# Row-tail initialisation, PSUM bank layout for gates and chunk transposes, and the form of the waits on the Pool and Vector queues

A Trainium2 kernel in raw Bass, reviewed for correctness before it was run.

## The reference

~~~python
import numpy as np
import jax
import jax.numpy as jnp
def _softmax(x, axis=-1):
    return jax.nn.softmax(x, axis=axis)
def _gelu(x):
    return jax.nn.gelu(x, approximate=True)
def _silu(x):
    return jax.nn.silu(x)
def _sigmoid(x):
    return jax.nn.sigmoid(x)
def _layernorm(x, axis=-1, eps=1e-05):
    m = jnp.mean(x, axis=axis, keepdims=True)
    v = jnp.var(x, axis=axis, keepdims=True)
    return (x - m) / jnp.sqrt(v + eps)
def _scatter_add(tgt, idx, src, axis=0):
    return tgt.at[idx].add(src)
def _segment_sum(src, seg, n):
    return jax.ops.segment_sum(src, seg, n)
kernel_name = 'mk_adj_ffn_d1_adj_r2_c822c0'
def setup_inputs(seed: int=0):
    np.random.seed(seed)
    _w = jnp.asarray
    def _rec_inputs():
        import jax
        import jax.numpy as jnp
        _gk = jax.random.key(seed)
        x = 7.22e-05 + 1 * jax.random.normal(jax.random.fold_in(_gk, 1), (128, 128, 128), jnp.float32)
        _a = jax.random.bernoulli(jax.random.fold_in(_gk, 2), 0.0625, (128, 128, 128))
        _a = jnp.logical_or(_a, jnp.swapaxes(_a, -1, -2))
        _a = jnp.logical_or(_a, jnp.eye(128, dtype=bool))
        _af = _a.astype(jnp.float32)
        _af = _af * jax.random.uniform(jax.random.fold_in(_gk, 3), (128, 128, 128), jnp.float32, 0.05, 1)
        adj = _af
        return (x, adj)
    x, adj = _rec_inputs()
    def _L0_gnn_setup():
        import jax, jax.numpy as jnp
        import numpy as np
        B, K, H = (32, 512, 128)
        LN_EPS = 1e-05
        def layer_norm(x, gamma, beta):
            mu = jnp.mean(x, axis=-1, keepdims=True)
            var = jnp.mean(jnp.square(x - mu), axis=-1, keepdims=True)
            return (x - mu) * jax.lax.rsqrt(var + LN_EPS) * gamma + beta
        key = jax.random.key(seed)
        k1, k2, k3, k4 = jax.random.split(key, 4)
        x = jax.random.normal(k1, (B, K, H), dtype=jnp.float32)
        adj = jax.random.uniform(k2, (B, K, K), dtype=jnp.float32)
        s = 1.0 / np.sqrt(H)
        W_rel = jax.random.normal(k3, (H, H), dtype=jnp.float32) * s
        b_rel = jnp.zeros((H,), dtype=jnp.float32)
        W_root = jax.random.normal(k4, (H, H), dtype=jnp.float32) * s
        ln_gamma = jnp.ones((H,), dtype=jnp.float32)
        ln_beta = jnp.zeros((H,), dtype=jnp.float32)
        return {'x': x, 'adj': adj, 'W_rel': W_rel, 'b_rel': b_rel, 'W_root': W_root, 'ln_gamma': ln_gamma, 'ln_beta': ln_beta}
    _L0_gnn_all = _L0_gnn_setup()
    _L0_gnn_in = {k: v for k, v in _L0_gnn_all.items() if k in ('W_rel', 'b_rel', 'W_root', 'ln_gamma', 'ln_beta')}
    del _L0_gnn_all
    def _L0_ffn_setup():
        import jax, jax.numpy as jnp
        import numpy as np
        B, S, D, E, H, K = (4, 2048, 128, 8, 256, 2)
        key = jax.random.key(seed)
        ks = jax.random.split(key, 6)
        x = jax.random.normal(ks[0], (B, S, D), jnp.float32)
        Wg = jax.random.normal(ks[1], (D, E), jnp.float32) * 0.02
        bg = jnp.zeros((E,), jnp.float32)
        W1 = jax.random.normal(ks[2], (E, D, H), jnp.float32) * 0.02
        b1 = jnp.zeros((E, H), jnp.float32)
        W2 = jax.random.normal(ks[3], (E, H, D), jnp.float32) * 0.02
        b2 = jnp.zeros((E, D), jnp.float32)
        return {'x': x, 'Wg': Wg, 'bg': bg, 'W1': W1, 'b1': b1, 'W2': W2, 'b2': b2}
    _L0_ffn_all = _L0_ffn_setup()
    _L0_ffn_in = {k: v for k, v in _L0_ffn_all.items() if k in ('Wg', 'bg', 'W1', 'b1', 'W2', 'b2')}
    del _L0_ffn_all
    return {'x': x, 'adj': adj, 'L0_gnn_W_rel': _L0_gnn_in['W_rel'], 'L0_gnn_b_rel': _L0_gnn_in['b_rel'], 'L0_gnn_W_root': _L0_gnn_in['W_root'], 'L0_gnn_ln_gamma': _L0_gnn_in['ln_gamma'], 'L0_gnn_ln_beta': _L0_gnn_in['ln_beta'], 'L0_ffn_Wg': _L0_ffn_in['Wg'], 'L0_ffn_bg': _L0_ffn_in['bg'], 'L0_ffn_W1': _L0_ffn_in['W1'], 'L0_ffn_b1': _L0_ffn_in['b1'], 'L0_ffn_W2': _L0_ffn_in['W2'], 'L0_ffn_b2': _L0_ffn_in['b2']}
def reference(x, adj, L0_gnn_W_rel, L0_gnn_b_rel, L0_gnn_W_root, L0_gnn_ln_gamma, L0_gnn_ln_beta, L0_ffn_Wg, L0_ffn_bg, L0_ffn_W1, L0_ffn_b1, L0_ffn_W2, L0_ffn_b2):
    import jax
    import jax.numpy as jnp
    def _L0_gnn_ref(x, adj, W_rel, b_rel, W_root, ln_gamma, ln_beta):
        import jax, jax.numpy as jnp
        import numpy as np
        B, K, H = (32, 512, 128)
        LN_EPS = 1e-05
        def layer_norm(x, gamma, beta):
            mu = jnp.mean(x, axis=-1, keepdims=True)
            var = jnp.mean(jnp.square(x - mu), axis=-1, keepdims=True)
            return (x - mu) * jax.lax.rsqrt(var + LN_EPS) * gamma + beta
        h = layer_norm(x, ln_gamma, ln_beta)
        agg = jnp.einsum('bij,bjh->bih', adj, h)
        conv = jnp.einsum('bkh,ho->bko', agg, W_rel) + b_rel + jnp.einsum('bkh,ho->bko', h, W_root)
        return x + jax.nn.relu(conv)
    def _L0_ffn_ref(x, Wg, bg, W1, b1, W2, b2):
        import jax, jax.numpy as jnp
        import numpy as np
        B, S, D, E, H, K = (4, 2048, 128, 8, 256, 2)
        Bv, Sv, Dv = x.shape
        gate_scores = x @ Wg + bg
        _, idx = jax.lax.top_k(gate_scores, K)
        mask = jax.nn.one_hot(idx, E, dtype=x.dtype).sum(axis=-2)
        xf = x.reshape(-1, Dv)
        mf = mask.reshape(-1, E)
        h = jax.nn.gelu(jnp.einsum('td,edh->teh', xf, W1) + b1[None], approximate=False)
        y = jnp.einsum('teh,ehd->ted', h, W2) + b2[None]
        out = jnp.einsum('ted,te->td', y, mf)
        return out.reshape(Bv, Sv, Dv)
    x = x + _L0_gnn_ref(_layernorm(x, axis=-1), adj, L0_gnn_W_rel, L0_gnn_b_rel, L0_gnn_W_root, L0_gnn_ln_gamma, L0_gnn_ln_beta)
    x = x + _L0_ffn_ref(_layernorm(x, axis=-1), L0_ffn_Wg, L0_ffn_bg, L0_ffn_W1, L0_ffn_b1, L0_ffn_W2, L0_ffn_b2)
    return x
_drawn_inputs = setup_inputs
def setup_inputs(seed=0):
    import zlib
    import numpy as np
    out = dict(_drawn_inputs(seed))
    spreads = {'L0_gnn_b_rel': (0.0, 0.299),
     'L0_gnn_ln_gamma': (1.0, 0.2),
     'L0_gnn_ln_beta': (0.0, 0.1),
     'L0_ffn_bg': (0.0, 0.1),
     'L0_ffn_b1': (0.0, 0.8),
     'L0_ffn_b2': (0.0, 0.1)}
    factors = {'L0_ffn_W1': 2.962}
    for name, (base, spread) in spreads.items():
        noise = np.random.default_rng([zlib.crc32(name.encode()), seed]).standard_normal(out[name].shape)
        drawn = base * np.exp(spread * noise) if base else spread * noise
        out[name] = jnp.asarray(drawn.astype(out[name].dtype))
    for name, factor in factors.items():
        out[name] = (out[name] * factor).astype(out[name].dtype)
    return out
~~~

## The kernel before

This version read memory that it had not written, or went out of bounds:

~~~text
RuntimeError: Attempt to read data for sbuf tensor row (id: 38) accessed memory that's partially uninitialized
~~~

~~~python
from contextlib import ExitStack
import numpy as np
import concourse.bass as bass
from concourse import mybir
F32 = mybir.dt.float32
BF16 = mybir.dt.bfloat16
U32 = mybir.dt.uint32
I32 = mybir.dt.int32
ALU = mybir.AluOpType
ACT = mybir.ActivationFunctionType
AX = mybir.AxisListType
P = 128
GRAPHS = 128
TOKENS = GRAPHS * P
UB = 4
UNITS = GRAPHS // UB
DEEP = 4
QUADS = UNITS // DEEP
E = 8
HID = 256
HT = HID // P
EPS = 1e-5
PAIRS = [(a, b) for a in range(E) for b in range(a + 1, E)]
NG = len(PAIRS)
C = 256
CJ = C // P
REGION = C + TOKENS
CHUNKS = (TOKENS - NG) // C + NG
CHUNKS += -CHUNKS % DEEP
CQUADS = CHUNKS // DEEP
ROW = 132
ID, MEAN, RSTD = P, P + 1, P + 2
PACK = HID + HT * P + HT
BIG = 1e38
T_IDENT = 0
T_TRI = T_IDENT + P
T_W = T_TRI + P
T_CODE = T_W + E
T_BASE = T_CODE + NG
T_VALS = T_BASE + NG
T_CHUNK = T_VALS + 4 * NG
T_COLS = T_CHUNK + 1
def constants():
    t = np.zeros((P, T_COLS), np.float32)
    t[:, T_IDENT:T_IDENT + P] = np.eye(P)
    t[:, T_TRI:T_TRI + P] = np.triu(np.ones((P, P)), 1)
    t[:, T_W:T_W + E] = E - np.arange(E)
    t[:, T_CODE:T_CODE + NG] = [(E - a) * E + (E - b) for a, b in PAIRS]
    t[:, T_BASE:T_BASE + NG] = [g * REGION + C for g in range(NG)]
    t[:, T_VALS + NG:T_VALS + 2 * NG] = [a for a, b in PAIRS]
    t[:, T_VALS + 2 * NG:T_VALS + 3 * NG] = [b for a, b in PAIRS]
    t[:, T_VALS + 3 * NG:T_VALS + 4 * NG] = np.arange(NG)
    t[:, T_CHUNK] = np.arange(P)
    ids = (np.arange(P)[:, None] + P * np.arange(GRAPHS)[None, :]).astype(np.uint32)
    pad = np.zeros((P, CJ * ROW), np.uint32)
    pad[:, ID::ROW] = TOKENS
    return t, ids, pad
def back(k, q, d):
    return (k, q - d) if q >= d else (k - 1, q - d + DEEP)
def exists(k, q, d, n):
    return not isinstance(k, int) or 0 <= DEEP * k + q - d < n
def count(engine, value):
    return value if isinstance(value, int) else engine.snap(value)
def build(nc, x, adj, W_rel, b_rel, W_root, gamma, beta, Wg, bg, W1, b1, W2, b2, table, ids, pad, out):
    rows_dram = nc.dram_tensor("rows_by_group", [NG * REGION, ROW], F32, kind="Internal").ap()
    with ExitStack() as ctx:
        def sb(name, shape, dt=F32):
            return ctx.enter_context(nc.sbuf_tensor(name, shape, dt))
        def sem(name):
            return ctx.enter_context(nc.semaphore(name))
        def sems(name, n):
            return [sem(f"{name}{i}") for i in range(n)]
        tab = sb("tab", [P, T_COLS])
        ident = tab[:, T_IDENT:T_IDENT + P]
        tok_ids = sb("tok_ids", [P, GRAPHS], U32)
        pad_rows = sb("pad_rows", [P, CJ * ROW], U32)
        tri = sb("tri", [P, P], BF16)
        tri_rest = sb("tri_rest", [P, P], BF16)
        ones = sb("ones", [P, P], BF16)
        ones_row = sb("ones_row", [1, P])
        base_row = sb("base_row", [1, UB, NG])
        w_rel = sb("w_rel", [P, P])
        w_root = sb("w_root", [P, P])
        brel_row = sb("brel_row", [1, UB * P])
        gam = sb("gam", [P, 1])
        bet = sb("bet", [P, 1])
        wg = sb("wg", [P, E])
        bgb = sb("bgb", [P, E])
        experts = sb("experts", [P, E, PACK])
        b2b = sb("b2b", [P, E, P])
        b2_pair = sb("b2_pair", [P, NG, P])
        xin = sb("xin", [P, DEEP, UB, P])
        ain = sb("ain", [P, DEEP, UB, P])
        st1 = sb("st1", [P, 2, UB, 6])
        mv1 = sb("mv1", [P, 2, UB, 2])
        var1 = sb("var1", [P, 2, 2, UB])
        std1 = sb("std1", [P, 2, 2, UB])
        rs1 = sb("rs1", [P, 2, 2, UB])
        xr_scale = sb("xr_scale", [P, 2, UB])
        xr_bias = sb("xr_bias", [P, 2, UB])
        z = sb("z", [P, 2, UB, P])
        hT = sb("hT", [P, 2, UB, P])
        aT = sb("aT", [P, 2, UB, P])
        pr = sb("pr", [P, 2, UB, P])
        xr = sb("xr", [P, 2, UB, P])
        row = sb("row", [P, DEEP, UB, ROW])
        row_u = row[:, :, :, :].bitcast(U32)
        st2 = sb("st2", [P, 2, UB, 6])
        mv2 = sb("mv2", [P, 2, UB, 2])
        var2 = sb("var2", [P, 2, UB])
        std2 = sb("std2", [P, 2, UB])
        xn = sb("xn", [P, 2, UB, P])
        xnT = sb("xnT", [P, 2, UB, P])
        g1 = sb("g1", [P, UB, E])
        g2 = sb("g2", [P, UB, E])
        eq = sb("eq", [P, UB, E])
        eqw = sb("eqw", [P, UB, E])
        m1 = sb("m1", [P, UB])
        m2 = sb("m2", [P, UB])
        w1 = sb("w1", [P, UB])
        w2 = sb("w2", [P, UB])
        wx = sb("wx", [P, UB])
        wn = sb("wn", [P, UB])
        code = sb("code", [P, UB])
        onehot = sb("onehot", [P, 2, UB, NG], BF16)
        rank_m = sb("rank_m", [P, UB, NG])
        pos = sb("pos", [P, DEEP, UB], U32)
        cnt = sb("cnt", [P, NG])
        cnt_up = sb("cnt_up", [P, NG], I32)
        nch_i = sb("nch_i", [P, NG], I32)
        nch = sb("nch", [P, NG])
        zero_g = sb("zero_g", [P, NG])
        c_end = sb("c_end", [P, NG])
        c_beg = sb("c_beg", [P, NG])
        in_beg = sb("in_beg", [P, NG])
        in_end = sb("in_end", [P, NG])
        in_g = sb("in_g", [P, NG])
        at = sb("at", [P, NG])
        last_at = sb("last_at", [P, NG])
        near = sb("near", [P, NG])
        picked = sb("picked", [P, 4, NG])
        chunk_cols = sb("chunk_cols", [P, 4], I32)
        chunk_tab = sb("chunk_tab", [1, CHUNKS * 4], I32)
        rows = sb("rows", [P, DEEP, CJ, ROW])
        rows_u = rows[:, :, :, :].bitcast(U32)
        wbuf = sb("wbuf", [P, DEEP, 2, PACK])
        xs = sb("xs", [P, 2, CJ, P])
        xsT = sb("xsT", [P, 2, C])
        xb = sb("xb", [P, DEEP, CJ, P])
        gT = sb("gT", [P, 2, 2, HT, C])
        ob = sb("ob", [P, DEEP, CJ, P])
        bank = [ctx.enter_context(nc.psum_tensor(f"bank{i}", [P, 512], F32)) for i in range(8)]
        def four(b):
            return b[:, :].rearrange("p (b c) -> p b c", b=UB)
        ps_z, ps_a, ps_p, ps_x = four(bank[0]), four(bank[1]), four(bank[2]), four(bank[5])
        ps_c = [four(bank[3]), four(bank[4])]
        ps_g = bank[6][:, 0:2 * UB * E].rearrange("p (t b e) -> p t b e", t=2, b=UB)
        ps_r = bank[7][:, 0:UB * NG].rearrange("p (b g) -> p b g", b=UB)
        ps_xs = bank[0][:, :].rearrange("p (t c) -> p t c", t=2)
        ps_h = [[bank[1 + 2 * t + s][:, :].rearrange("p (k c) -> p k c", k=HT) for s in range(2)] for t in range(2)]
        ps_y = [bank[5 + t][:, 0:C].rearrange("p (j c) -> p j c", j=CJ) for t in range(2)]
        s_tab = sem("tables_in")
        s_small = sem("small_weights_in")
        s_exp = sem("experts_in")
        s_pad = sem("padding_rows_out")
        s_ready = sem("constants_built")
        s_setup = sem("setup_step")
        s_b2 = sem("b2_pairs_built")
        s_x = sems("x_in", DEEP)
        s_adj = sems("adj_in", DEEP)
        s_ln1 = sem("ln1_step")
        s_var1 = sem("var1_ready")
        s_std1 = sem("std1_ready")
        s_coef = sem("residual_coefs_ready")
        s_z = sem("z_ready")
        s_psz = sem("zT_in_psum")
        s_psa = sem("adjT_in_psum")
        s_hT = sem("hT_ready")
        s_aT = sem("adjT_ready")
        s_psp = sem("h_wrel_in_psum")
        s_pr = sem("h_wrel_ready")
        s_conv = sem("conv_in_psum")
        s_xr = sem("residual_ready")
        s_x1 = sem("x1_ready")
        s_ln2 = sem("ln2_step")
        s_var2 = sem("var2_ready")
        s_std2 = sem("std2_ready")
        s_rstd = sem("rstd2_ready")
        s_xn = sem("xn_ready")
        s_psx = sem("xnT_in_psum")
        s_xnT = sem("xnT_ready")
        s_gate = sem("gates_in_psum")
        s_gread = sem("gates_read")
        s_top = sem("top2_step")
        s_hot = sem("onehot_ready")
        s_rank = sem("ranks_in_psum")
        s_rread = sem("ranks_read")
        s_cnt = sem("counts_in_psum")
        s_pos = sem("positions_ready")
        s_rid = sem("row_ids_ready")
        s_scat = sems("rows_scattered", DEEP)
        s_tb = sem("chunk_table_step")
        s_tbd = sem("chunk_table_ready")
        s_tbm = sem("chunk_table_in_row")
        s_rows = sems("rows_in", DEEP)
        s_w = sem("weights_copied")
        s_xs = sem("chunk_normed")
        s_xb = sem("chunk_residual_ready")
        s_psxs = sem("chunk_xT_in_psum")
        s_xsT = sem("chunk_xT_ready")
        s_h = sem("hidden_in_psum")
        s_gel = sem("gelu_ready")
        s_y = sem("y_in_psum")
        s_ob = sem("out_rows_ready")
        s_out = sems("out_rows_scattered", DEEP)
        SMALL = 8
        block = ctx.enter_context(nc.Block())
        @block.sync
        def _(sp):
            sp.dma_start(tab[:, :], table).then_inc(s_tab, 16)
            def load(k, q, back_exists):
                if back_exists:
                    sp.wait_ge(s_xr, DEEP * (k - 1) + q + 1)
                    sp.wait_ge(s_z, DEEP * (k - 1) + q + 1)
                sp.dma_start(xin[:, q], x[bass.ds(UB * DEEP * k + UB * q, UB)].rearrange("b p c -> p b c"))\
                    .then_inc(s_x[q], 16)
                if back_exists:
                    sp.wait_ge(s_psa, DEEP * (k - 1) + q + 1)
                sp.dma_start(ain[:, q], adj[bass.ds(UB * DEEP * k + UB * q, UB)].rearrange("b p c -> p b c"))\
                    .then_inc(s_adj[q], 16)
            for q in range(DEEP):
                load(0, q, False)
            with sp.Fori(1, QUADS) as k:
                for q in range(DEEP):
                    load(k, q, True)
            sp.wait_ge(s_tbd, 1)
            sp.dma_start(chunk_tab[0:1, :].rearrange("o (c v) -> o c v", v=4), chunk_cols[0:CHUNKS, :])\
                .then_inc(s_tbm, 16)
            sp.wait_ge(s_tbm, 16)
            sp.wait_ge(s_pad, 16)
            for q in range(DEEP):
                sp.wait_ge(s_scat[q], 16 * UB * QUADS)
            def load_rows(k, q, back_exists):
                if back_exists:
                    sp.wait_ge(s_out[q], 16 * CJ * k)
                first = sp.value_load(chunk_tab[0:1, bass.ds(4 * (DEEP * k + q), 1)], min_val=0,
                                      max_val=NG * REGION - C)
                sp.dma_start(rows[:, q], rows_dram[bass.ds(first, C)].rearrange("(p j) c -> p j c", j=CJ))\
                    .then_inc(s_rows[q], 16)
            for q in range(DEEP):
                load_rows(0, q, False)
            with sp.Fori(1, CQUADS) as k:
                for q in range(DEEP):
                    load_rows(k, q, True)
            for q in range(DEEP):
                sp.wait_ge(s_out[q], 16 * CJ * CQUADS)
        @block.gpsimd
        def _(pool):
            pool.memset(ones[:, :], 1.0).then_inc(s_ready, 1)
            pool.memset(ones_row[:, :], 1.0).then_inc(s_ready, 1)
            pool.memset(zero_g[:, :], 0.0).then_inc(s_ready, 1)
            pool.wait_ge(s_small, 16 * SMALL)
            def scatter(k, q, back_exists):
                units_in = count(pool, DEEP * k + q + 1)
                scattered = count(pool, 16 * UB * k)
                pool.wait_ge(s_small, 16 * SMALL)
                if back_exists:
                    pool.wait_ge(s_scat[q], scattered)
                pool.tensor_copy(row_u[:, q, :, ID], tok_ids[:, bass.ds(UB * DEEP * k + UB * q, UB)])\
                    .then_inc(s_rid, 1)
                pool.wait_ge(s_small, 16 * SMALL)
                pool.wait_ge(s_rid, units_in)
                pool.wait_ge(s_rstd, units_in)
                pool.wait_ge(s_pos, units_in)
                for b in range(UB):
                    pool.indirect_dma_start(rows_dram, bass.IndirectOffsetOnAxis(ap=pos[:, q, b:b + 1], axis=0),
                                            row[:, q, b], None).then_inc(s_scat[q], 16)
            for q in range(DEEP):
                scatter(0, q, False)
            with pool.Fori(1, QUADS) as k:
                for q in range(DEEP):
                    scatter(k, q, True)
            def scatter_out(k, q):
                chunks_in = count(pool, DEEP * k + q + 1)
                pool.wait_ge(s_small, 16 * SMALL)
                pool.wait_ge(s_ob, chunks_in)
                for j in range(CJ):
                    pool.indirect_dma_start(out, bass.IndirectOffsetOnAxis(ap=rows_u[:, q, j, ID:ID + 1], axis=0),
                                            ob[:, q, j], None, bounds_check=TOKENS - 1, oob_is_err=False)\
                        .then_inc(s_out[q], 16)
            with pool.Fori(0, CQUADS) as k:
                for q in range(DEEP):
                    scatter_out(k, q)
        @block.scalar
        def _(act):
            act.dma_start(pad_rows[:, :], pad).then_inc(s_small, 16)
            act.dma_start(tok_ids[:, :], ids).then_inc(s_small, 16)
            act.dma_start(w_rel[:, :], W_rel).then_inc(s_small, 16)
            act.dma_start(w_root[:, :], W_root).then_inc(s_small, 16)
            act.dma_start(brel_row[0:1, :].rearrange("o (b c) -> o b c", b=UB),
                          b_rel[None, None, :].to_broadcast([1, UB, P])).then_inc(s_small, 16)
            act.dma_start(gam[:, :], gamma[:, None]).then_inc(s_small, 16)
            act.dma_start(bet[:, :], beta[:, None]).then_inc(s_small, 16)
            act.dma_start(wg[:, :], Wg).then_inc(s_small, 16)
            act.dma_start(bgb[:, :], bg[None, :].to_broadcast([P, E])).then_inc(s_exp, 16)
            act.dma_start(experts[:, :, 0:HID], W1.rearrange("e d h -> d e h")).then_inc(s_exp, 16)
            for k in range(HT):
                act.dma_start(experts[:, :, HID + k * P:HID + (k + 1) * P],
                              W2[:, k * P:(k + 1) * P, :].rearrange("e h d -> h e d")).then_inc(s_exp, 16)
                act.dma_start(experts[:, :, HID + HT * P + k], b1[:, k * P:(k + 1) * P].rearrange("e h -> h e"),
                              allow_slow_non_contiguous=True).then_inc(s_exp, 16)
            act.dma_start(b2b[:, :, :], b2[None, :, :].to_broadcast([P, E, P])).then_inc(s_exp, 16)
            act.wait_ge(s_small, 16 * SMALL)
            act.dma_start(rows_dram.bitcast(U32).rearrange("(g r) c -> g r c", g=NG)[:, 0:C, :]
                          .rearrange("g (p j) c -> p g (j c)", j=CJ),
                          pad_rows[:, None, :].to_broadcast([P, NG, CJ * ROW])).then_inc(s_pad, 16)
            def first(k, q):
                n, t = DEEP * k + q, q % 2
                act.wait_ge(s_psa, n + 1)
                if exists(k, q, 2, UNITS):
                    act.wait_ge(s_conv, n - 1)
                act.activation(aT[:, t], ps_a, ACT.Copy).then_inc(s_aT, 1)
                act.wait_ge(s_var1, n + 1)
                act.activation(std1[:, t], var1[:, t], ACT.Sqrt).then_inc(s_std1, 1)
                act.wait_ge(s_psz, n + 1)
                act.activation(hT[:, t], ps_z, ACT.Identity, bias=bet[:, :], scale=gam[:, :]).then_inc(s_hT, 1)
                act.wait_ge(s_coef, n + 1)
                if exists(k, q, 2, UNITS):
                    act.wait_ge(s_x1, n - 1)
                for b in range(UB):
                    last = act.activation(xr[:, t, b], xin[:, q, b], ACT.Identity, bias=xr_bias[:, t, b:b + 1],
                                          scale=xr_scale[:, t, b:b + 1])
                last.then_inc(s_xr, 1)
                act.wait_ge(s_psp, n + 1)
                act.activation(pr[:, t], ps_p, ACT.Copy).then_inc(s_pr, 1)
            def second(k, q):
                n, t = DEEP * k + q, q % 2
                act.wait_ge(s_var2, n + 1)
                act.activation(std2[:, t], var2[:, t], ACT.Sqrt).then_inc(s_std2, 1)
                act.wait_ge(s_psx, n + 1)
                if exists(k, q, 2, UNITS):
                    act.wait_ge(s_gate, n - 1)
                act.activation(xnT[:, t], ps_x, ACT.Copy).then_inc(s_xnT, 1)
            def slots(k):
                for q in range(DEEP):
                    if exists(k, q, 0, UNITS):
                        first(k, q)
                    if exists(k, q, 1, UNITS):
                        second(*back(k, q, 1))
            slots(0)
            with act.Fori(1, QUADS) as k:
                slots(k)
            slots(QUADS)
            def chunk_xT(k, q):
                n, t = DEEP * k + q, q % 2
                act.wait_ge(s_psxs, n + 1)
                if exists(k, q, 2, CHUNKS):
                    act.wait_ge(s_h, n - 1)
                act.activation(xsT[:, t], ps_xs[:, t], ACT.Copy).then_inc(s_xsT, 1)
            def gelus(k, q):
                n, t = DEEP * k + q, q % 2
                act.wait_ge(s_w, n + 1)
                act.wait_ge(s_h, n + 1)
                if exists(k, q, 2, CHUNKS):
                    act.wait_ge(s_y, n - 1)
                for s in range(2):
                    for h in range(HT):
                        last = act.activation(gT[:, t, s, h], ps_h[t][s][:, h], ACT.Gelu,
                                              bias=wbuf[:, q, s, HID + HT * P + h:HID + HT * P + h + 1])
                last.then_inc(s_gel, 1)
            def chunk_slots(k):
                for q in range(DEEP):
                    chunk_xT(k, q)
                    if exists(k, q, 1, CHUNKS):
                        gelus(*back(k, q, 1))
            chunk_slots(0)
            with act.Fori(1, CQUADS) as k:
                chunk_slots(k)
            gelus(*back(CQUADS, 0, 1))
        @block.vector
        def _(dve):
            dve.wait_ge(s_tab, 16)
            dve.wait_ge(s_ready, 3)
            dve.tensor_copy(tri[:, :], tab[:, T_TRI:T_TRI + P]).then_inc(s_setup, 1)
            dve.tensor_scalar(tri_rest[:, :], tab[:, T_TRI:T_TRI + P], -1.0, 1.0, ALU.mult, ALU.add)\
                .then_inc(s_setup, 1)
            dve.tensor_copy(base_row[:, :, :], tab[0:1, None, T_BASE:T_BASE + NG].to_broadcast([1, UB, NG]))\
                .then_inc(s_setup, 1)
            def ln1_stats(k, q):
                n, t = DEEP * k + q, q % 2
                dve.wait_ge(s_x[q], 16 * k + 16)
                for b in range(UB):
                    last = dve.bn_stats(st1[:, t, b], xin[:, q, b])
                last.then_inc(s_ln1, 1)
                in_stats = count(dve, 3 * n + 1)
                dve.wait_ge(s_tab, 16)
                dve.wait_ge(s_ln1, in_stats)
                for b in range(UB):
                    last = dve.bn_aggr(mv1[:, t, b], st1[:, t, b])
                last.then_inc(s_ln1, 1)
                dve.wait_ge(s_ln1, 3 * n + 2)
                dve.tensor_scalar(var1[:, t, 0], mv1[:, t, :, 1], EPS, None, ALU.add)
                dve.tensor_scalar(var1[:, t, 1], mv1[:, t, :, 1], 1.0 + EPS, EPS * EPS, ALU.mult, ALU.add)\
                    .then_inc(s_var1, 1)
            def ln1_apply(k, q):
                n, t = DEEP * k + q, q % 2
                dve.wait_ge(s_std1, n + 1)
                dve.reciprocal(rs1[:, t], std1[:, t]).then_inc(s_ln1, 1)
                dve.wait_ge(s_ln1, 3 * n + 3)
                dve.tensor_scalar(xr_scale[:, t], rs1[:, t, 0], 1.0, None, ALU.add)
                dve.scalar_tensor_tensor(xr_bias[:, t], mv1[:, t, :, 0], -1.0, rs1[:, t, 0], ALU.mult, ALU.mult)\
                    .then_inc(s_coef, 1)
                if exists(k, q, 2, UNITS):
                    dve.wait_ge(s_psz, n - 1)
                for b in range(UB):
                    last = dve.tensor_scalar(z[:, t, b], xin[:, q, b], mv1[:, t, b, 0:1], rs1[:, t, 1, b:b + 1],
                                             ALU.subtract, ALU.mult)
                last.then_inc(s_z, 1)
            def x1_stats(k, q):
                n, t = DEEP * k + q, q % 2
                dve.wait_ge(s_conv, n + 1)
                dve.wait_ge(s_xr, n + 1)
                if exists(k, q, DEEP, UNITS):
                    dve.wait_ge(s_scat[q], 16 * UB * k)
                dve.scalar_tensor_tensor(row[:, q, :, 0:P], ps_c[t], 0.0, xr[:, t], ALU.max, ALU.add)\
                    .then_inc(s_x1, 1)
                dve.wait_ge(s_x1, n + 1)
                for b in range(UB):
                    last = dve.bn_stats(st2[:, t, b], row[:, q, b, 0:P])
                last.then_inc(s_ln2, 1)
                in_stats = count(dve, 2 * n + 1)
                dve.wait_ge(s_tab, 16)
                dve.wait_ge(s_ln2, in_stats)
                for b in range(UB):
                    last = dve.bn_aggr(mv2[:, t, b], st2[:, t, b])
                last.then_inc(s_ln2, 1)
                dve.wait_ge(s_ln2, 2 * n + 2)
                dve.tensor_scalar(var2[:, t], mv2[:, t, :, 1], EPS, None, ALU.add).then_inc(s_var2, 1)
                dve.tensor_copy(row[:, q, :, MEAN], mv2[:, t, :, 0])
            def x1_norm(k, q):
                n, t = DEEP * k + q, q % 2
                dve.wait_ge(s_std2, n + 1)
                dve.reciprocal(row[:, q, :, RSTD], std2[:, t]).then_inc(s_rstd, 1)
                dve.wait_ge(s_rstd, n + 1)
                if exists(k, q, 2, UNITS):
                    dve.wait_ge(s_psx, n - 1)
                for b in range(UB):
                    last = dve.tensor_scalar(xn[:, t, b], row[:, q, b, 0:P], row[:, q, b, MEAN:MEAN + 1],
                                             row[:, q, b, RSTD:RSTD + 1], ALU.subtract, ALU.mult)
                last.then_inc(s_xn, 1)
            w_bc = tab[:, None, T_W:T_W + E].to_broadcast([P, UB, E])
            def top2(k, q):
                n, t = DEEP * k + q, q % 2
                STEPS = 12
                def step(i, ins):
                    ins.then_inc(s_top, 1)
                    dve.wait_ge(s_top, STEPS * n + i)
                def per_graph(v):
                    return v[:, :, None].to_broadcast([P, UB, E])
                dve.wait_ge(s_gate, n + 1)
                dve.tensor_tensor(g1[:, :, :], ps_g[:, t], bgb[:, None, :].to_broadcast([P, UB, E]), ALU.add)\
                    .then_inc(s_gread, 1)
                dve.wait_ge(s_gread, n + 1)
                step(1, dve.tensor_reduce(m1[:, :], g1[:, :, :], AX.X, ALU.max))
                step(2, dve.tensor_tensor(eq[:, :, :], g1[:, :, :], per_graph(m1), ALU.is_equal))
                step(3, dve.tensor_tensor(eqw[:, :, :], eq[:, :, :], w_bc, ALU.mult))
                step(4, dve.tensor_reduce(w1[:, :], eqw[:, :, :], AX.X, ALU.max))
                step(5, dve.tensor_tensor(eq[:, :, :], w_bc, per_graph(w1), ALU.is_equal))
                step(6, dve.scalar_tensor_tensor(g2[:, :, :], eq[:, :, :], -BIG, g1[:, :, :], ALU.mult, ALU.add))
                step(7, dve.tensor_reduce(m2[:, :], g2[:, :, :], AX.X, ALU.max))
                step(8, dve.tensor_tensor(eq[:, :, :], g2[:, :, :], per_graph(m2), ALU.is_equal))
                step(9, dve.tensor_tensor(eqw[:, :, :], eq[:, :, :], w_bc, ALU.mult))
                step(10, dve.tensor_reduce(w2[:, :], eqw[:, :, :], AX.X, ALU.max))
                dve.tensor_tensor(wx[:, :], w1[:, :], w2[:, :], ALU.max)
                step(11, dve.tensor_tensor(wn[:, :], w1[:, :], w2[:, :], ALU.min))
                step(12, dve.scalar_tensor_tensor(code[:, :], wx[:, :], float(E), wn[:, :], ALU.mult, ALU.add))
                if exists(k, q, 2, UNITS):
                    dve.wait_ge(s_cnt, n - 1)
                dve.tensor_tensor(onehot[:, t], tab[:, None, T_CODE:T_CODE + NG].to_broadcast([P, UB, NG]),
                                  code[:, :, None].to_broadcast([P, UB, NG]), ALU.is_equal).then_inc(s_hot, 1)
            def positions(k, q):
                n, t = DEEP * k + q, q % 2
                dve.wait_ge(s_rank, n + 1)
                dve.tensor_tensor(rank_m[:, :, :], ps_r, onehot[:, t], ALU.mult).then_inc(s_rread, 1)
                dve.wait_ge(s_rread, n + 1)
                with nc.allow_low_precision(reason="whole numbers below 2^24, summed in float32"):
                    dve.tensor_reduce(pos[:, q], rank_m[:, :, :], AX.X, ALU.add).then_inc(s_pos, 1)
            def slots(k):
                for q in range(DEEP):
                    if exists(k, q, 0, UNITS):
                        ln1_stats(k, q)
                    if exists(k, q, 2, UNITS):
                        top2(*back(k, q, 2))
                    if exists(k, q, 0, UNITS):
                        ln1_apply(k, q)
                    if exists(k, q, 1, UNITS):
                        x1_stats(*back(k, q, 1))
                    if exists(k, q, 2, UNITS):
                        positions(*back(k, q, 2))
                    if exists(k, q, 1, UNITS):
                        x1_norm(*back(k, q, 1))
            dve.wait_ge(s_exp, 16 * (3 + 2 * HT))
            g = 0
            for a in range(E - 1):
                n = E - 1 - a
                last = dve.tensor_tensor(b2_pair[:, g:g + n], b2b[:, a:a + 1].to_broadcast([P, n, P]),
                                         b2b[:, a + 1:E], ALU.add)
                g += n
            last.then_inc(s_b2, 1)
            slots(0)
            with dve.Fori(1, QUADS) as k:
                slots(k)
            slots(QUADS)
            STEPS = 0
            def step(ins):
                nonlocal STEPS
                STEPS += 1
                ins.then_inc(s_tb, 1)
                dve.wait_ge(s_tb, STEPS)
            base = tab[:, T_BASE:T_BASE + NG]
            chunk = tab[:, T_CHUNK:T_CHUNK + 1]
            vals = tab[:, T_VALS:T_VALS + 4 * NG].rearrange("p (v g) -> p v g", v=4)
            dve.wait_ge(s_cnt, UNITS)
            step(dve.tensor_tensor(cnt[:, :], ps_r[:, 0], base, ALU.subtract))
            step(dve.tensor_scalar(cnt_up[:, :], cnt[:, :], float(C - 1), None, ALU.add))
            step(dve.tensor_scalar(nch_i[:, :], cnt_up[:, :], C.bit_length() - 1, None, ALU.logical_shift_right))
            step(dve.tensor_copy(nch[:, :], nch_i[:, :]))
            step(dve.tensor_tensor_scan(c_end[:, :], nch[:, :], zero_g[:, :], 0.0, ALU.add, ALU.add))
            step(dve.tensor_tensor(c_beg[:, :], c_end[:, :], nch[:, :], ALU.subtract))
            dve.tensor_scalar(in_beg[:, :], c_beg[:, :], chunk, None, ALU.is_le)
            dve.tensor_scalar(in_end[:, :], c_end[:, :], chunk, None, ALU.is_gt)
            dve.tensor_scalar(at[:, :], c_beg[:, :], chunk, -float(C), ALU.subtract, ALU.mult)
            step(dve.tensor_scalar(last_at[:, :], cnt[:, :], -float(C), None, ALU.add))
            dve.tensor_tensor(in_g[:, :], in_beg[:, :], in_end[:, :], ALU.mult)
            step(dve.tensor_tensor(near[:, :], at[:, :], last_at[:, :], ALU.min))
            step(dve.tensor_tensor(vals[:, 0], near[:, :], base, ALU.add))
            step(dve.tensor_tensor(picked[:, :, :], vals, in_g[:, None, :].to_broadcast([P, 4, NG]), ALU.mult))
            with nc.allow_low_precision(reason="whole numbers below 2^24, summed in float32"):
                dve.tensor_reduce(chunk_cols[:, :], picked[:, :, :], AX.X, ALU.add).then_inc(s_tbd, 1)
            dve.wait_ge(s_tbm, 16)
            def value(n, v, top):
                return dve.value_load(chunk_tab[0:1, bass.ds(4 * n + v, 1)], min_val=0, max_val=top)
            def prepare(k, q):
                n, t = DEEP * k + q, q % 2
                if exists(k, q, DEEP, CHUNKS):
                    dve.wait_ge(s_y, n + 1 - DEEP)
                for s in range(2):
                    e = value(n, 1 + s, E - 1)
                    last = dve.tensor_copy(wbuf[:, q, s], experts[:, bass.ds(e, 1)].rearrange("p o c -> p (o c)"))
                last.then_inc(s_w, 1)
                dve.wait_ge(s_rows[q], 16 * k + 16)
                if exists(k, q, 2, CHUNKS):
                    dve.wait_ge(s_psxs, n - 1)
                for j in range(CJ):
                    last = dve.tensor_scalar(xs[:, t, j], rows[:, q, j, 0:P], rows[:, q, j, MEAN:MEAN + 1],
                                             rows[:, q, j, RSTD:RSTD + 1], ALU.subtract, ALU.mult)
                last.then_inc(s_xs, 1)
                g = value(n, 3, NG - 1)
                dve.tensor_tensor(xb[:, q], rows[:, q, :, 0:P],
                                  b2_pair[:, bass.ds(g, 1)].to_broadcast([P, CJ, P]), ALU.add).then_inc(s_xb, 1)
            def finish(k, q):
                n, t = DEEP * k + q, q % 2
                dve.wait_ge(s_y, n + 1)
                if exists(k, q, DEEP, CHUNKS):
                    dve.wait_ge(s_out[q], 16 * CJ * k)
                dve.wait_ge(s_xb, n + 1)
                dve.tensor_tensor(ob[:, q], ps_y[t], xb[:, q], ALU.add).then_inc(s_ob, 1)
            def chunk_slots(k):
                for q in range(DEEP):
                    if exists(k, q, 0, CHUNKS):
                        prepare(k, q)
                    if exists(k, q, 3, CHUNKS):
                        finish(*back(k, q, 3))
            chunk_slots(0)
            with dve.Fori(1, CQUADS) as k:
                chunk_slots(k)
            chunk_slots(CQUADS)
        @block.tensor
        def _(pe):
            def transposes(k, q):
                n, t = DEEP * k + q, q % 2
                pe.wait_ge(s_adj[q], 16 * k + 16)
                if exists(k, q, 1, UNITS):
                    pe.wait_ge(s_aT, n)
                for b in range(UB):
                    last = pe.transpose(ps_a[:, b], ain[:, q, b], ident)
                last.then_inc(s_psa, 1)
                pe.wait_ge(s_z, n + 1)
                if exists(k, q, 1, UNITS):
                    pe.wait_ge(s_hT, n)
                for b in range(UB):
                    last = pe.transpose(ps_z[:, b], z[:, t, b], ident)
                last.then_inc(s_psz, 1)
            def gnn(k, q):
                n, t = DEEP * k + q, q % 2
                if exists(k, q, 2, UNITS):
                    pe.wait_ge(s_x1, n - 1)
                pe.matmul(ps_c[t], ones_row[:, :], brel_row[:, :], start=True, stop=False,
                          skip_group_check=True)
                pe.wait_ge(s_hT, n + 1)
                if exists(k, q, 1, UNITS):
                    pe.wait_ge(s_pr, n)
                for b in range(UB):
                    last = pe.matmul(ps_p[:, b], hT[:, t, b], w_rel[:, :], start=True, stop=True)
                last.then_inc(s_psp, 1)
                for b in range(UB):
                    pe.matmul(ps_c[t][:, b], hT[:, t, b], w_root[:, :], start=False, stop=False,
                              skip_group_check=True)
                pe.wait_ge(s_aT, n + 1)
                pe.wait_ge(s_pr, n + 1)
                for b in range(UB):
                    last = pe.matmul(ps_c[t][:, b], aT[:, t, b], pr[:, t, b], start=False, stop=b == UB - 1,
                                     skip_group_check=True)
                last.then_inc(s_conv, 1)
            def gates(k, q):
                n, t = DEEP * k + q, q % 2
                pe.wait_ge(s_xn, n + 1)
                if exists(k, q, 1, UNITS):
                    pe.wait_ge(s_xnT, n)
                for b in range(UB):
                    last = pe.transpose(ps_x[:, b], xn[:, t, b], ident)
                last.then_inc(s_psx, 1)
                pe.wait_ge(s_xnT, n + 1)
                if exists(k, q, 2, UNITS):
                    pe.wait_ge(s_gread, n - 1)
                for b in range(UB):
                    last = pe.matmul(ps_g[:, t, b], xnT[:, t, b], wg[:, :], start=True, stop=True)
                last.then_inc(s_gate, 1)
            def ranks(k, q):
                n, t = DEEP * k + q, q % 2
                pe.wait_ge(s_hot, n + 1)
                last = pe.matmul(ps_r, tri[:, :], onehot[:, t], start=False, stop=False, skip_group_check=True)
                for b in range(UB - 1):
                    m = UB - 1 - b
                    last = pe.matmul(ps_r[:, b + 1:UB], ones[:, :],
                                     onehot[:, t, b:b + 1].to_broadcast([P, m, NG]),
                                     start=False, stop=False, skip_group_check=True)
                last.then_inc(s_rank, 1)
            def counts(k, q):
                n, t = DEEP * k + q, q % 2
                pe.wait_ge(s_rread, n + 1)
                pe.matmul(ps_r, tri_rest[:, :], onehot[:, t], start=False, stop=False, skip_group_check=True)
                for b in range(1, UB):
                    last = pe.matmul(ps_r[:, 0:b], ones[:, :], onehot[:, t, b:b + 1].to_broadcast([P, b, NG]),
                                     start=False, stop=False, skip_group_check=True)
                last.then_inc(s_cnt, 1)
            def slots(k):
                for q in range(DEEP):
                    if exists(k, q, 0, UNITS):
                        transposes(k, q)
                    if exists(k, q, 2, UNITS):
                        ranks(*back(k, q, 2))
                    if exists(k, q, 0, UNITS):
                        gnn(k, q)
                    if exists(k, q, 2, UNITS):
                        counts(*back(k, q, 2))
                    if exists(k, q, 1, UNITS):
                        gates(*back(k, q, 1))
            pe.wait_ge(s_tab, 16)
            pe.wait_ge(s_ready, 3)
            pe.wait_ge(s_setup, 3)
            pe.wait_ge(s_small, 16 * SMALL)
            pe.matmul(ps_r, ones_row[:, :], base_row[:, :, :], start=True, stop=False, skip_group_check=True)
            slots(0)
            with pe.Fori(1, QUADS) as k:
                slots(k)
            slots(QUADS)
            def chunk_transpose(k, q):
                n, t = DEEP * k + q, q % 2
                pe.wait_ge(s_xs, n + 1)
                if exists(k, q, 2, CHUNKS):
                    pe.wait_ge(s_xsT, n - 1)
                for j in range(CJ):
                    last = pe.transpose(ps_xs[:, t, j * P:(j + 1) * P], xs[:, t, j], ident)
                last.then_inc(s_psxs, 1)
            def up(k, q):
                n, t = DEEP * k + q, q % 2
                pe.wait_ge(s_w, n + 1)
                pe.wait_ge(s_xsT, n + 1)
                if exists(k, q, 2, CHUNKS):
                    pe.wait_ge(s_gel, n - 1)
                for s in range(2):
                    for h in range(HT):
                        last = pe.matmul(ps_h[t][s][:, h], wbuf[:, q, s, h * P:(h + 1) * P], xsT[:, t],
                                         start=True, stop=True)
                last.then_inc(s_h, 1)
            def down(k, q):
                n, t = DEEP * k + q, q % 2
                pe.wait_ge(s_gel, n + 1)
                if exists(k, q, 2, CHUNKS):
                    pe.wait_ge(s_ob, n - 1)
                for j in range(CJ):
                    for s in range(2):
                        for h in range(HT):
                            last = pe.matmul(ps_y[t][:, j], gT[:, t, s, h, j * P:(j + 1) * P],
                                             wbuf[:, q, s, HID + h * P:HID + (h + 1) * P],
                                             start=s + h == 0, stop=s + h == HT)
                last.then_inc(s_y, 1)
            def chunk_slots(k):
                for q in range(DEEP):
                    if exists(k, q, 0, CHUNKS):
                        chunk_transpose(k, q)
                    if exists(k, q, 1, CHUNKS):
                        up(*back(k, q, 1))
                    if exists(k, q, 2, CHUNKS):
                        down(*back(k, q, 2))
            chunk_slots(0)
            with pe.Fori(1, CQUADS) as k:
                chunk_slots(k)
            chunk_slots(CQUADS)
INPUTS = ["x", "adj", "L0_gnn_W_rel", "L0_gnn_b_rel", "L0_gnn_W_root", "L0_gnn_ln_gamma", "L0_gnn_ln_beta",
          "L0_ffn_Wg", "L0_ffn_bg", "L0_ffn_W1", "L0_ffn_b1", "L0_ffn_W2", "L0_ffn_b2"]
def kernel(**inputs):
    import numpy as _np
    import concourse.bacc as _bacc
    from concourse import mybir as _mybir
    from concourse.bass_utils import run_bass_kernel_spmd as _run
    nc = _bacc.Bacc("TRN2", target_bir_lowering=False, num_devices=1)
    arrays, args = {}, []
    named = [(n, _np.ascontiguousarray(inputs[n])) for n in INPUTS]
    named += list(zip(["shape_table", "token_ids", "padding_rows"], constants()))
    for name, a in named:
        arrays[f"in_{name}"] = a
        args.append(nc.dram_tensor(f"in_{name}", a.shape, _mybir.dt.from_np(a.dtype), kind="ExternalInput").ap())
    out = nc.dram_tensor("out_rows", (TOKENS, P), _mybir.dt.float32, kind="ExternalOutput").ap()
    build(nc, *args, out)
    r = _run(nc, [arrays], core_ids=[0])
    return r.results[0]["out_rows"].reshape(GRAPHS, P, P)
~~~

## The change

The kernel runs the GNN layer unit by unit, scatters each finished token row into a DRAM region chosen by its pair of top-2 experts, then runs the expert FFN over 256-row chunks of single-pair tokens. This version fills the last column of the `row` buffer so that the whole 132-word row can be scattered. It gives the gate scores a single PSUM buffer and the two chunk-transpose buffers a bank each, so that no two engines work in one bank at a time. It also replaces the snapped counters and repeated constant waits with direct waits, each followed by a `sem_inc` that nothing waits on.

~~~diff
--- before.py
+++ after.py
@@ -58,10 +58,8 @@
 def back(k, q, d):
     return (k, q - d) if q >= d else (k - 1, q - d + DEEP)
 def exists(k, q, d, n):
     return not isinstance(k, int) or 0 <= DEEP * k + q - d < n
-def count(engine, value):
-    return value if isinstance(value, int) else engine.snap(value)
 def build(nc, x, adj, W_rel, b_rel, W_root, gamma, beta, Wg, bg, W1, b1, W2, b2, table, ids, pad, out):
     rows_dram = nc.dram_tensor("rows_by_group", [NG * REGION, ROW], F32, kind="Internal").ap()
     with ExitStack() as ctx:
         def sb(name, shape, dt=F32):
@@ -153,11 +151,11 @@
         def four(b):
             return b[:, :].rearrange("p (b c) -> p b c", b=UB)
         ps_z, ps_a, ps_p, ps_x = four(bank[0]), four(bank[1]), four(bank[2]), four(bank[5])
         ps_c = [four(bank[3]), four(bank[4])]
-        ps_g = bank[6][:, 0:2 * UB * E].rearrange("p (t b e) -> p t b e", t=2, b=UB)
+        ps_g = bank[6][:, 0:UB * E].rearrange("p (b e) -> p b e", b=UB)
         ps_r = bank[7][:, 0:UB * NG].rearrange("p (b g) -> p b g", b=UB)
-        ps_xs = bank[0][:, :].rearrange("p (t c) -> p t c", t=2)
+        ps_xs = [bank[0][:, 0:C], bank[7][:, 0:C]]
         ps_h = [[bank[1 + 2 * t + s][:, :].rearrange("p (k c) -> p k c", k=HT) for s in range(2)] for t in range(2)]
         ps_y = [bank[5 + t][:, 0:C].rearrange("p (j c) -> p j c", j=CJ) for t in range(2)]
         s_tab = sem("tables_in")
         s_small = sem("small_weights_in")
@@ -212,8 +210,10 @@
         s_gel = sem("gelu_ready")
         s_y = sem("y_in_psum")
         s_ob = sem("out_rows_ready")
         s_out = sems("out_rows_scattered", DEEP)
+        s_turn_pool = sem("pool_wait_done")
+        s_turn_dve = sem("dve_wait_done")
         SMALL = 8
         block = ctx.enter_context(nc.Block())
         @block.sync
         def _(sp):
@@ -258,21 +258,20 @@
         def _(pool):
             pool.memset(ones[:, :], 1.0).then_inc(s_ready, 1)
             pool.memset(ones_row[:, :], 1.0).then_inc(s_ready, 1)
             pool.memset(zero_g[:, :], 0.0).then_inc(s_ready, 1)
+            pool.memset(row[:, :, :, RSTD + 1:ROW], 0.0).then_inc(s_ready, 1)
             pool.wait_ge(s_small, 16 * SMALL)
             def scatter(k, q, back_exists):
-                units_in = count(pool, DEEP * k + q + 1)
-                scattered = count(pool, 16 * UB * k)
-                pool.wait_ge(s_small, 16 * SMALL)
                 if back_exists:
-                    pool.wait_ge(s_scat[q], scattered)
+                    pool.wait_ge(s_scat[q], 16 * UB * k)
+                pool.sem_inc(s_turn_pool, 1)
                 pool.tensor_copy(row_u[:, q, :, ID], tok_ids[:, bass.ds(UB * DEEP * k + UB * q, UB)])\
                     .then_inc(s_rid, 1)
-                pool.wait_ge(s_small, 16 * SMALL)
-                pool.wait_ge(s_rid, units_in)
-                pool.wait_ge(s_rstd, units_in)
-                pool.wait_ge(s_pos, units_in)
+                pool.wait_ge(s_rid, DEEP * k + q + 1)
+                pool.wait_ge(s_rstd, DEEP * k + q + 1)
+                pool.wait_ge(s_pos, DEEP * k + q + 1)
+                pool.sem_inc(s_turn_pool, 1)
                 for b in range(UB):
                     pool.indirect_dma_start(rows_dram, bass.IndirectOffsetOnAxis(ap=pos[:, q, b:b + 1], axis=0),
                                             row[:, q, b], None).then_inc(s_scat[q], 16)
             for q in range(DEEP):
@@ -280,11 +279,10 @@
             with pool.Fori(1, QUADS) as k:
                 for q in range(DEEP):
                     scatter(k, q, True)
             def scatter_out(k, q):
-                chunks_in = count(pool, DEEP * k + q + 1)
-                pool.wait_ge(s_small, 16 * SMALL)
-                pool.wait_ge(s_ob, chunks_in)
+                pool.wait_ge(s_ob, DEEP * k + q + 1)
+                pool.sem_inc(s_turn_pool, 1)
                 for j in range(CJ):
                     pool.indirect_dma_start(out, bass.IndirectOffsetOnAxis(ap=rows_u[:, q, j, ID:ID + 1], axis=0),
                                             ob[:, q, j], None, bounds_check=TOKENS - 1, oob_is_err=False)\
                         .then_inc(s_out[q], 16)
@@ -355,9 +353,9 @@
                 n, t = DEEP * k + q, q % 2
                 act.wait_ge(s_psxs, n + 1)
                 if exists(k, q, 2, CHUNKS):
                     act.wait_ge(s_h, n - 1)
-                act.activation(xsT[:, t], ps_xs[:, t], ACT.Copy).then_inc(s_xsT, 1)
+                act.activation(xsT[:, t], ps_xs[t], ACT.Copy).then_inc(s_xsT, 1)
             def gelus(k, q):
                 n, t = DEEP * k + q, q % 2
                 act.wait_ge(s_w, n + 1)
                 act.wait_ge(s_h, n + 1)
@@ -379,9 +377,9 @@
             gelus(*back(CQUADS, 0, 1))
         @block.vector
         def _(dve):
             dve.wait_ge(s_tab, 16)
-            dve.wait_ge(s_ready, 3)
+            dve.wait_ge(s_ready, 4)
             dve.tensor_copy(tri[:, :], tab[:, T_TRI:T_TRI + P]).then_inc(s_setup, 1)
             dve.tensor_scalar(tri_rest[:, :], tab[:, T_TRI:T_TRI + P], -1.0, 1.0, ALU.mult, ALU.add)\
                 .then_inc(s_setup, 1)
             dve.tensor_copy(base_row[:, :, :], tab[0:1, None, T_BASE:T_BASE + NG].to_broadcast([1, UB, NG]))\
@@ -391,11 +389,10 @@
                 dve.wait_ge(s_x[q], 16 * k + 16)
                 for b in range(UB):
                     last = dve.bn_stats(st1[:, t, b], xin[:, q, b])
                 last.then_inc(s_ln1, 1)
-                in_stats = count(dve, 3 * n + 1)
-                dve.wait_ge(s_tab, 16)
-                dve.wait_ge(s_ln1, in_stats)
+                dve.wait_ge(s_ln1, 3 * n + 1)
+                dve.sem_inc(s_turn_dve, 1)
                 for b in range(UB):
                     last = dve.bn_aggr(mv1[:, t, b], st1[:, t, b])
                 last.then_inc(s_ln1, 1)
                 dve.wait_ge(s_ln1, 3 * n + 2)
@@ -427,11 +424,10 @@
                 dve.wait_ge(s_x1, n + 1)
                 for b in range(UB):
                     last = dve.bn_stats(st2[:, t, b], row[:, q, b, 0:P])
                 last.then_inc(s_ln2, 1)
-                in_stats = count(dve, 2 * n + 1)
-                dve.wait_ge(s_tab, 16)
-                dve.wait_ge(s_ln2, in_stats)
+                dve.wait_ge(s_ln2, 2 * n + 1)
+                dve.sem_inc(s_turn_dve, 1)
                 for b in range(UB):
                     last = dve.bn_aggr(mv2[:, t, b], st2[:, t, b])
                 last.then_inc(s_ln2, 1)
                 dve.wait_ge(s_ln2, 2 * n + 2)
@@ -457,9 +453,9 @@
                     dve.wait_ge(s_top, STEPS * n + i)
                 def per_graph(v):
                     return v[:, :, None].to_broadcast([P, UB, E])
                 dve.wait_ge(s_gate, n + 1)
-                dve.tensor_tensor(g1[:, :, :], ps_g[:, t], bgb[:, None, :].to_broadcast([P, UB, E]), ALU.add)\
+                dve.tensor_tensor(g1[:, :, :], ps_g, bgb[:, None, :].to_broadcast([P, UB, E]), ALU.add)\
                     .then_inc(s_gread, 1)
                 dve.wait_ge(s_gread, n + 1)
                 step(1, dve.tensor_reduce(m1[:, :], g1[:, :, :], AX.X, ALU.max))
                 step(2, dve.tensor_tensor(eq[:, :, :], g1[:, :, :], per_graph(m1), ALU.is_equal))
@@ -620,12 +616,12 @@
                 for b in range(UB):
                     last = pe.transpose(ps_x[:, b], xn[:, t, b], ident)
                 last.then_inc(s_psx, 1)
                 pe.wait_ge(s_xnT, n + 1)
-                if exists(k, q, 2, UNITS):
-                    pe.wait_ge(s_gread, n - 1)
-                for b in range(UB):
-                    last = pe.matmul(ps_g[:, t, b], xnT[:, t, b], wg[:, :], start=True, stop=True)
+                if exists(k, q, 1, UNITS):
+                    pe.wait_ge(s_gread, n)
+                for b in range(UB):
+                    last = pe.matmul(ps_g[:, b], xnT[:, t, b], wg[:, :], start=True, stop=True)
                 last.then_inc(s_gate, 1)
             def ranks(k, q):
                 n, t = DEEP * k + q, q % 2
                 pe.wait_ge(s_hot, n + 1)
@@ -656,9 +652,9 @@
                         counts(*back(k, q, 2))
                     if exists(k, q, 1, UNITS):
                         gates(*back(k, q, 1))
             pe.wait_ge(s_tab, 16)
-            pe.wait_ge(s_ready, 3)
+            pe.wait_ge(s_ready, 4)
             pe.wait_ge(s_setup, 3)
             pe.wait_ge(s_small, 16 * SMALL)
             pe.matmul(ps_r, ones_row[:, :], base_row[:, :, :], start=True, stop=False, skip_group_check=True)
             slots(0)
@@ -670,9 +666,9 @@
                 pe.wait_ge(s_xs, n + 1)
                 if exists(k, q, 2, CHUNKS):
                     pe.wait_ge(s_xsT, n - 1)
                 for j in range(CJ):
-                    last = pe.transpose(ps_xs[:, t, j * P:(j + 1) * P], xs[:, t, j], ident)
+                    last = pe.transpose(ps_xs[t][:, j * P:(j + 1) * P], xs[:, t, j], ident)
                 last.then_inc(s_psxs, 1)
             def up(k, q):
                 n, t = DEEP * k + q, q % 2
                 pe.wait_ge(s_w, n + 1)
~~~

## The check

The check is the build for the chip, then a run in the instruction-level simulator with its race detector on. The run must end, and the outputs must be finite and agree with the reference within bounds. The ways it can end:

A. it passes
B. a data race: two accesses to the same memory (SBUF, PSUM or DRAM) that nothing orders, a PSUM bank conflict among them
C. a semaphore race: a wait that different increments can meet, or an increment or clear that is not ordered with a wait and can change what the wait sees
D. deadlock or hang: instructions wait on each other for ever, whether the build finds the cycle, the simulator stops, or the run times out
E. NaN or inf turns up in an output or on the way
F. wrong values: finite, but they differ from the reference by more than the check allows
G. a read of memory that was never written or still holds another tile's data, or an access out of bounds
H. the build refuses the kernel: no space, an operand or instruction that the hardware rules do not allow, or a check of the builder such as low-precision accumulation
I. the chip stops the program with an error

## The review, before the run

**The earlier fault.** The scatter reads `row[:, q, b]`, columns 0..131.
- Columns 0..127 and 129 come from `x1_stats`, 128 from the Pool copy, 130 from the reciprocal.
- `row[:, :, :, RSTD + 1:ROW]` is column 131 for every slot.
- The order is memset, `s_ready`, `dve.wait_ge(s_ready, 4)`, later `s_rstd` and `s_pos`, then the Pool wait.

There are exactly four increments of `s_ready`, so a wait for 4 needs all of them.

**PSUM, phase 1.** The Trainium skill's PSUM page counts two engines in one bank and quadrant as a collision even at disjoint columns.
- Bank 6: gates of unit n wait `s_gread` ≥ n, so the Vector read of unit n-1 is done. That read opens Vector slot n+1 and the gates close PE slot n+1, so there is no cycle.
- Banks 0, 1, 2 and 5 wait `s_hT`, `s_aT`, `s_pr` and `s_xnT`. Banks 3/4 wait `s_x1` ≥ n-1.
- Bank 7: `counts` waits `s_rread` ≥ n+1, and the next `ranks` follows it on PE.

**PSUM, phase 2.**
- `ps_xs` is now in banks 0 and 7. The final read `ps_r[:, 0]` precedes every `s_xs` increment on Vector, and bank 7 is first rewritten after `s_xs` ≥ 2.
- `ps_h` uses banks 1–4 under `s_gel`; `ps_y` uses 5/6 under `s_ob`. Phase 1's last readers are covered by `s_aT`, `s_pr`, `s_xn`, `s_xnT` and `s_hot`.
- The `ps_r` group is never stopped, and plain transposes now enter its bank. Its matmuls carry `skip_group_check=True`; a residual group-check risk remains.

**Counts.**
- `s_ln1` is 3 per unit, `s_ln2` 2, `s_top` 12.
- `s_scat[q]` ends at 16·4·8 = 512, as SP expects.
- `CHUNKS` is 63+28 = 91, rounded to 92, so `CQUADS` is 23 and `s_out[q]` ends at 736.
- `s_exp` has 7 DMAs, equal to 3+2·HT.
- The tails `slots(QUADS)`, `chunk_slots(CQUADS)` and the last `gelus` finish units 30/31 and chunks 89–91.
- `s_turn_pool` and `s_turn_dve` are only incremented, so they cannot make a wait ambiguous or block.

**Buffer reuse.**
- `row`/`pos` wait `s_scat[q]`; `xin` waits `s_xr` and `s_z`; `ain` waits `s_psa`.
- `onehot` waits `s_cnt` n-1; `wbuf` waits `s_y` n-3; `rows` and `ob` wait `s_out[q]`.
- The dropped waits on `s_small` and `s_tab` were repeats of earlier ones on the same queue.

**Unwritten DRAM.** A chunk starts at base + min(local·256, cnt-256). When cnt < 256 it falls back into padding rows that were written. Surplus chunks pick row 0, also padding, with ID = `TOKENS`, which the bounds check drops.

**Numerics.** The double LayerNorm folds to v(1+ε)+ε², as coded. Pair code, ranks and `b2_pair` order agree. Row positions stay below 465,920, exact in float32. A near tie in the top 2 could flip one token, but that is unlikely.

**Least trusted place.** Chunk scatters into `out`. The last chunk of a group with more than 256 tokens usually overlaps the previous one: 585 tokens give starts 0, 256 and 329, so 183 rows are written twice. The two scatters use different `s_out[q]`, and Pool issues the second after `s_ob` only. The skill's DMA page says that sharing a queue does not order two DMAs. Both writes carry the same values, so the result is right, but a detector following indirect destinations byte by byte would object if nothing ordered the two scatters. One treating a scatter as touching the whole tensor would already object in phase 1, where four scatters are in flight and the padding DMA is unordered with them. Rows within one DMA are unique apart from dropped padding. The values are safe.

The dynamic loops and phase 2 are another uncertainty, since the previous run stopped at a scatter's read of `row`. The `sem_inc` form is new, but it takes register waits off the Pool instructions and `bn_aggr`.

Chances: A 54%, B 22%, C 3%, D 4%, E 1%, F 6%, G 3%, H 6%, I 1%.

Forecast: A.

## The result

The version passed the check.

## Why

**The row tail.** The earlier version stopped with "Attempt to read data for sbuf tensor row (id: 38) accessed memory that's partially uninitialized". `ROW` is 132. Columns 0 to 127 and 129 come from `x1_stats`, 128 from the Pool copy and 130 from the reciprocal. Nothing in that version wrote column 131, yet the scatter source `row[:, q, b]` covers it.

The new line `pool.memset(row[:, :, :, RSTD + 1:ROW], 0.0).then_inc(s_ready, 1)` writes that column in all four slots once. No later instruction overwrites it. Its order to the scatter runs through `dve.wait_ge(s_ready, 4)`, the later Vector increments of `s_rstd`, and Pool's wait on `s_rstd`. Clearing from column `RSTD` would also have cleared the reciprocal's target, which is harmless here because `s_ready` orders the memset before the reciprocal. Clearing one slot would have left the other three unwritten. Neither variant was run.

**The chunk transposes.** `ps_xs` was two halves of bank 0. In PE slot n+1, `chunk_transpose` of chunk n+1 comes before `up` of chunk n, and of the two only `up` waits for the ScalarE copy of chunk n. A PE write and a ScalarE read could therefore meet in bank 0. Now `ps_xs = [bank[0][:, 0:C], bank[7][:, 0:C]]`, and `pe.wait_ge(s_xsT, n - 1)` covers the reuse of each bank. The old layout was not seen to fail, since its run ended on `row`.

Bank 7 held the rank sums. Vector's last read, `ps_r[:, 0]`, precedes every `s_xs` increment in its program, and PE first reuses the bank after `s_xs` reaches 2. Bank 0's last reader in phase 1 is the activation into `hT`, which PE has awaited through `s_hT`.

**The gate scores.** Gates of unit n wait for `s_gread` at n, so the single buffer is read before it is rewritten. The order has a second support: in the same PE slot `ranks` of unit n-1 has already waited for `s_hot` at n, and Vector increments that after the gate read. Waiting for n+1 instead would ask for the read of gates not yet computed, and would block.

**Waits and counts.** `s_turn_pool` and `s_turn_dve` are never waited on, so they cannot release anything early. The waits name totals that the loops do produce: 64 per unit on `s_scat[q]`, ending at 512; 32 per chunk on `s_out[q]`, ending at 736; three per unit on `s_ln1`; two on `s_ln2`.

**DRAM and values.** A group with fewer than 256 tokens starts its chunk inside padding rows that were written. Surplus chunks load region 0's padding, whose `ID` is `TOKENS` and is dropped by the bounds check. Positions stay below 465,920, exact in float32.

**What is not settled.** Overlapping last chunks write the same output rows through two scatters. The values are equal, so either order is right. The pass does not tell whether the detector follows indirect destinations, or whether any group overlapped in a way it would notice. Nor does it show whether the `sem_inc` form was needed, or whether the snapped counters would have passed with the memset alone; neither was run.

## On a chip

On a chip a shared queue alone does not order the overlapping `out` scatters, since the Trainium skill's page "DMA: Bandwidth & Descriptors" says that a shared queue does not order two DMAs. By the code both write equal values, so the result should not depend on the order. The size of the Sqrt and Gelu table error was not printed in any run here. The Sqrt error could move a near tie in the top 2; the Gelu comes after the gates and could not.

## The review in hindsight

The forecast was right. The deciding step was the column count of `row`, which tied the earlier tool message to column 131 and then followed the new memset through `s_ready` and `s_rstd` to the scatter. The second was the check that bank 7's last Vector read comes before any `s_xs` increment.

The argument has small flaws. "That read opens Vector slot n+1" is not exact: `ln1_stats` comes first in the slot and `top2` second. The conclusion stands, and the stronger order was missed: `ranks` has already waited for `s_hot` in that PE slot. The phase 2 list of last readers leaves out `s_hT`, which is what releases bank 0.

The review also did not say why `ps_xs` had to be split, though the order of `chunk_transpose` before `up` shows it. The 22% on a data race appears to rest mainly on the overlapping `out` scatters, the review's least trusted place. The pass shows only that the check did not object.

## What to carry to other kernels

When a DMA moves a whole padded row, count every column of the row against its writers, including columns that no computation uses. When two halves of a PSUM buffer share a bank, a wait for the same half two trips back does not by itself keep the writing engine out while another engine reads the other half; look for separate banks, each with its own reuse wait, or for a wait that covers the last read of either half. When a bank is taken over by a later phase, find its last reader and the semaphore through which the new writer learns of it.
